# A change to a kernel

A Trainium2 kernel in raw Bass. Each change is traced through the code before it is run; then its result is given, and at the end why.

## The inputs

From the reference program:

~~~python
kernel_name = 'mk_seq_postln_d2_jaxref_r8_f1d74d'
~~~

The reference program's inputs, by name, type and shape:

~~~text
L0_attn_hidden_states: float32 [2, 2048, 128]
L0_attn_conv_w: float32 [128, 4]
L0_attn_Wq: float32 [128, 64]
L0_attn_Wk: float32 [128, 64]
L0_attn_Wv: float32 [128, 128]
L0_attn_Wb: float32 [128, 4]
L0_attn_Wg: float32 [128, 128]
L0_attn_norm_w: float32 [32]
L0_attn_Wo: float32 [128, 128]
L0_ffn_gate_w: float32 [128, 8]
L0_ffn_w1: float32 [8, 128, 512]
L0_ffn_b1: float32 [8, 512]
L0_ffn_w2: float32 [8, 512, 128]
L0_ffn_b2: float32 [8, 128]
L1_attn_wq_w: float32 [128, 128]
L1_attn_wq_b: float32 [128]
L1_attn_wk_w: float32 [128, 128]
L1_attn_wk_b: float32 [128]
L1_attn_wv_w: float32 [128, 128]
L1_attn_wv_b: float32 [128]
L1_attn_wo_w: float32 [128, 128]
L1_attn_wo_b: float32 [128]
L1_ffn_Wr: float32 [128, 8]
L1_ffn_br: float32 [8]
L1_ffn_W1: float32 [8, 128, 256]
L1_ffn_W3: float32 [8, 128, 256]
L1_ffn_W2: float32 [8, 256, 128]
~~~

## The kernel

This version passes the check below. Parts that the changes do not touch are left out, as marked.

~~~python
from contextlib import ExitStack
import concourse.bass as bass
from concourse import mybir
F32 = mybir.dt.float32
U32 = mybir.dt.uint32
I32 = mybir.dt.int32
ALU = mybir.AluOpType
ACT = mybir.ActivationFunctionType
AX = mybir.AxisListType
P = 128
B, L, D = 2, 2048, 128
BLOCKS = B * L // P
PER = BLOCKS // B
H, DK, DV = 4, 16, 32
QK = H * DK
CH = 32
SUB = 16
NC = P // CH
# ... lines 19 to 21 left out
E = 8
EPS = 1e-5
# ... lines 24 to 26 left out
def take(nc, name):
    TAKEN.append(nc.alloc_semaphore(name))
    return TAKEN[-1]
# ... lines 30 to 41 left out
GROUPS = B * PER // 4
# ... lines 43 to 49 left out
def span_of(g):
    at = (g % B) * L + (g // B) * 512
    return slice(at, at + 512)
# ... lines 53 to 69 left out
    to, of = halves(now.rearrange("p (b h) c -> p b h c", b=B)), halves(all_steps)
# ... lines 71 to 74 left out
def stage_project(nc, io, sb):
    with ExitStack() as st:
        def tmp(name, shp):
            return st.enter_context(nc.sbuf_tensor(name, shp, F32))
        def sem(name):
            return take(nc, name)
        def bank(name, shp):
            return st.enter_context(nc.psum_tensor(name, shp, F32))
        x, vk, kq, kqT, gk, gateT, mb, ident = (sb[n] for n in ("r", "vk", "kq", "kqT", "gk", "gateT", "mb", "ident"))
        mask_s, eye, ones_h = sb["mask_s"], sb["eye"], sb["ones_h"]
# ... lines 85 to 88 left out
        sq = own[:, 9 * 256:11 * 256].rearrange("p (n c) -> p n c", n=4)
# ... lines 90 to 99 left out
        wT, b_q, b_k, b_v, b_o, tri, of_j, of_jd, b_qj, S = (sb["l_" + n] for n in (
            "wT", "b_q", "b_k", "b_v", "b_o", "tri", "of_j", "of_jd", "b_qj", "S"))
# ... lines 102 to 107 left out
        x_in, w_in, cw_in = [sem(f"x_in{g}") for g in range(GROUPS)], sem("w_in"), sem("cw_in")
        const, masks = sem("p_const"), sem("p_masks")
        xT_ps, xT_sb, taps, conv_done, h_done = (sem(n) for n in ("xT_ps", "xT_sb", "taps", "conv_done", "h_done"))
        proj, gate_ps, gate_done, squared, tanhed, v_done = (sem(n) for n in ("proj", "gate_ps", "gate_done", "squared", "tanhed", "v_done"))
        sums, guess, root, normed, n_step = (sem(n) for n in ("sums", "guess", "root", "normed", "n_step"))
# ... lines 113 to 119 left out
        with nc.Block() as block:
# ... lines 121 to 158 left out
            def _(pool):
                made = 0
                def keep_where(ap, base, pattern, mult, op=ALU.is_ge, fill=0.0):
                    nonlocal made
                    pool.wait_ge(const, made)
                    pool.affine_select(out=ap, in_=ap, compare_op=op, fill=fill, base=base, pattern=pattern,
                                       channel_multiplier=mult).then_inc(const, 1)
# ... lines 166 to 173 left out
                made = 7
# ... lines 175 to 184 left out
                for ap, base, pattern, mult, at in ((tri2[:, :, :], 0, [[-LC, 2], [0, LC]], 1, 2), (of_head[:, :], 0, [[-DH, NH]], 1, 2),
                                                    (tri2[:, :, :], 0, [[LC, 2], [1, LC]], -1, 3), (of_head[:, :], DH - 1, [[DH, NH]], -1, 4)):
                    pool.wait_ge(l_const, at)
                    pool.affine_select(out=ap, in_=ap, compare_op=ALU.is_ge, fill=0.0, base=base, pattern=pattern,
                                       channel_multiplier=mult).then_inc(l_const, 1)
                pool.memset(S[:, :, 1, 3, 1], 0.0)
                def scale_rows(g):
# ... lines 192 to 194 left out
                    pool.tensor_tensor(gb[:, :, :, :], steps_of(gk, g)[:, :, :, SUB:CH], spread(mb[:, s, :, 1], SUB), ALU.mult).then_inc(a_step, 1)
# ... lines 196 to 200 left out
                for g in range(GROUPS + 2):
# ... lines 202 to 213 left out
                    if 1 <= g <= GROUPS:
                        pool.wait_ge(normed, g)
                        pool.tensor_copy(steps_of(vk, g - 1)[:, :, :, DV:RW], kqn[(g - 1) % 2][:, :, 0, :, 0:DK]).then_inc(k_copied, 1)
# ... lines 217 to 219 left out
            def _(pe):
# ... lines 221 to 269 left out
                pe.wait_ge(w_in, 16 * 5)
# ... lines 271 to 290 left out
            def _(act):
# ... lines 292 to 305 left out
                for g in range(GROUPS + 2):
# ... lines 307 to 314 left out
                    if g < GROUPS:
# ... lines 316 to 318 left out
                        act.activation(sq[:, :, :].rearrange("p (a j) c -> p a j c", a=2), kq_of(g)[:, :, :, 0:QKW], ACT.Square).then_inc(squared, 1)
# ... lines 320 to 324 left out
                        act.activation(th[:, :, :].rearrange("p (a j) h -> p a j h", a=2), kq_of(g)[:, :, :, QKW:QKW + H], ACT.Tanh, scale=0.5).then_inc(tanhed, 1)
                        act.activation(steps_of(vk, g)[:, :, :, 0:DV], psV[:, :, :].rearrange("p n (h c) -> p n h c", h=H), ACT.Copy).then_inc(v_done, 1)
                        act.wait_ge(gate_ps, g + 1)
                        act.activation(gateT[:, span_of(g)], psG[:, :], ACT.Silu).then_inc(gate_done, 1)
# ... lines 329 to 341 left out
            def _(dve):
                def convolve(g):
                    out, b, at = conv[g % 2][:, :], g % B, 512 * (g // B)
# ... lines 345 to 347 left out
                    nc.vector.tensor_scalar(out, xT[:, b, at:at + 512], cw[:, 0:1], None, ALU.mult).then_inc(taps, 1)
# ... lines 349 to 352 left out
                def normalise(g):
                    dve.wait_ge(squared, g + 1)
                    nc.vector.tensor_reduce(n2[:, :], sq[:, :, :].rearrange("p n (h c) -> p (n h) c", c=DK), AX.X, ALU.add).then_inc(sums, 1)
# ... lines 356 to 359 left out
                def scale_kq(g):
                    dve.wait_ge(root, NEWTON * g + NEWTON)
# ... lines 362 to 377 left out
                nc.vector.tensor_reduce(eye[:, :], ident[:, :].rearrange("p (c l) -> p l c", c=NC), AX.X, ALU.add).then_inc(masks, 1)
# ... lines 379 to 409 left out
DH = D // NH
HALF = PER // 2 * P
def half_of(dram, b, u):
    at = b * L + u * HALF
    return dram[at:at + HALF]
# ... lines 415 to 422 left out
def invert_step(eng, m, A, T, prod, step):
# ... lines 424 to 426 left out
    pr = prod[:, 0:H * rows * cols].rearrange("p (h j i) -> p h j i", h=H, j=cols)
    if m:
        eng.wait_ge(step, 2 * m)
# ... lines 430 to 436 stand in the diff
        def sem(name):
            return take(nc, name)
        def bank(name, shp):
            return st.enter_context(nc.psum_tensor(name, shp, F32))
        vk, kq, kqT, gk, mb, tinv, oT = (sb[n] for n in ("vk", "kq", "kqT", "gk", "mb", "tinv", "oT"))
# ... lines 442 to 445 left out
        y0, zz, uw = (tmp(n, [P, B * H * RW + CH]) for n in ("y0", "zz", "uw"))
        on = [tmp(f"on{i}", [P, NC, B, 2 * CH]) for i in range(2)]
        mt, qe = tmp("mt", [P, NC, B, CH]), tmp("qe", [P, B, NC, CH])
        S = tmp("S", [P, NC, B, DV])
        psY = bank("d_psY", [P, 2, 512])
        psC, psS, psO = bank("d_psC", [P, NC, 512]), bank("d_psS", [P, B, DV]), bank("d_psO", [P, B, P])
        vk_in, kq_in, gk_in, y_ps, y_sb, z_ps, z_sb, w_ps, uw_done, c_ps, on_done, qe_done, s_ps, s_sb, o_ps, const = (
# ... lines 453 to 459 stand in the diff
            return slice(c * CH, (c + 1) * CH)
        def key(c):
            return slice(c * CH, c * CH + DK)
# ... lines 463 to 472 left out
        def y_of(bh):
            return slice(nth_of(bh) * RW, (nth_of(bh) + 1) * RW)
        def z_of(bh):
            return slice(HALF_W + nth_of(bh) * RW, HALF_W + (nth_of(bh) + 1) * RW)
        with nc.Block() as block:
            @block.sync
            def _(sp):
                for i in range(2):
                    sp.wait_ge(a_stored[i], 16 * GROUPS // 2)
# ... lines 482 to 484 left out
                for t in range(1, PER):
# ... lines 486 to 489 left out
                    if t == 8:
                        sp.wait_ge(t_stored, 16 * B)
                        for b in range(B):
                            sp.dma_start(tinv[:, b * PER + PER // 2:(b + 1) * PER], half_of(io["t_dram"], b, 1).rearrange("(n p) c -> p n c", p=P)).then_inc(back, 16)
                    if t == 9:
                        sp.dma_start(wo[:, :], io["L0_Wo"][:, :]).then_inc(o_in, 16)
                        for h in range(H):
                            sp.dma_start(nw[h * DV:(h + 1) * DV, :], io["L0_norm_w"].rearrange("(n a) -> n a", a=1)).then_inc(o_in, 16)
                    if t == 10:
                        for to, name in zip(router, ("L0_ffn_gate_w", "L1_ffn_Wr")):
                            sp.dma_start(to[:, :], io[name][:, :]).then_inc(router_in, 16)
                    sp.wait_ge(y_ps, t)
                    sp.dma_start(vk_now[:, :, :].rearrange("p h c -> p (h c)"), vk[:, t].rearrange("p b h c -> p (b h c)")).then_inc(vk_in, 16)
                    sp.wait_ge(z_ps, t)
                    load_now(sp, gk_now[:, :, :], gk[:, t], gk_in)
                    if t >= 2:
                        sp.wait_ge(c_ps, t - 1)
                        load_now(sp, kq_now[:, :, :], kq[:, t - 1], kq_in)
                sp.wait_ge(c_ps, PER - 1)
                load_now(sp, kq_now[:, :, :], kq[:, PER - 1], kq_in)
                sp.wait_ge(kq_in, 48 * PER)
                sp.wait_ge(o_in, 16 * (H + 1))
                sp.wait_ge(router_in, 32)
            @block.gpsimd
            def _(pool):
                pool.wait_ge(first_back, 16 * B)
                for t in range(PER):
                    if t == PER // 2:
                        pool.wait_ge(back, 16 * B)
                    for i, used in ((0, y_ps), (1, w_ps)):
                        if t:
                            pool.wait_ge(used, t)
                        for b in range(B):
                            n = t + b * PER
# ... lines 524 to 532 left out
                        pool.wait_ge(t_set, 1 + H)
                    if t == 1:
                        pool.wait_ge(a_in, 16 * B)
                    if 1 <= t < 6:
# ... lines 537 to 548 stand in the diff
                    for bh in IN_TURN:
                        for c in range(NC):
                            mm = nc.tensor.matmul(psY[row(place(c, bh % H)), side(bh), y_of(bh)], tb[i][:, bh // H, bh % H].rearrange("p s i -> p (s i)")[row(c)],
                                                  right(bh)[row(c)], start=True, stop=True)
# ... lines 553 to 560 left out
                def across(t, start):
# ... lines 562 to 565 left out
                    for bh in IN_TURN:
                        for c in range(NC):
                            at = key(place(c, bh % H))
# ... lines 569 to 575 left out
                def per_chunk(t, b):
# ... lines 577 to 579 left out
                    for h in range(H):
                        bh, at = b * H + h, seat(b * H + h)
# ... lines 582 to 585 left out
                    for h in range(H):
                        bh, at = b * H + h, seat(b * H + h)
# ... lines 588 to 591 left out
                    for h in range(H):
                        bh, at = b * H + h, seat(b * H + h)
# ... lines 594 to 599 left out
                def scan(t, c):
                    if c == 0:
                        pe.wait_ge(qe_done, t + 1)
                    else:
                        pe.wait_ge(s_sb, NC * (t + 1) + c + 1)
# ... lines 605 to 612 left out
                    mm.then_inc(o_ps, 1)
# ... lines 614 to 629 left out
                pe.wait_ge(uw_done, PER)
                per_chunk(PER - 1, 0)
                scan(PER - 2, 3)
                per_chunk(PER - 1, 1)
                for c in range(NC):
                    scan(PER - 1, c)
            @block.scalar
            def _(act):
                def collect(t):
                    act.wait_ge(qe_done, t + 1)
                    act.activation(on[t % 2][:, :, :, :], psC[:, :, 0:B * P].rearrange("p c (b l) -> p c b l", b=B)[:, :, :, RW:RW + 2 * CH], ACT.Copy)\
                        .then_inc(on_done, 1)
                for t in range(PER):
                    act.wait_ge(y_ps, t + 1)
                    if t:
                        act.wait_ge(uw_done, t)
                    act.activation(wide(y0), psY[:, :, 0:HALF_W], ACT.Copy).then_inc(y_sb, 1)
                    act.wait_ge(z_ps, t + 1)
# ... lines 648 to 653 stand in the diff
                def state(t, c):
                    dve.wait_ge(s_ps, NC * t + c + NC)
                    if c == 0:
                        dve.wait_ge(on_done, t + 1)
                    dve.wait_ge(o_ps, NC * t + c + 1)
                    nc.vector.tensor_tensor(S[:, (c + 1) % NC], psS[:, :, :], on[t % 2][:, c, :, 0:CH], ALU.add).then_inc(s_sb, 1)
                def outputs(t):
# ... lines 661 to 667 stand in the diff
                    nc.vector.tensor_tensor(mt[:, :, :, 0:DK], eye[:, 0:DK].unsqueeze(1).unsqueeze(1).broadcast_to([P, NC, B, DK]),
                                            c_out[:, :, :, 0:DK], ALU.subtract)
                    q = kqT[:, t:t + PER + 1:PER, 1].rearrange("p b (c l) -> p c b l", c=NC)
# ... lines 671 to 673 left out
                dve.sem_inc(s_sb, NC + 1)
                for t in range(PER + 1):
                    if t >= 2:
                        for c in range(1, NC):
# ... lines 678 to 681 left out
                    if t < PER:
                        dve.wait_ge(w_ps, t + 1)
                        dve.wait_ge(y_sb, t + 1)
                        nc.vector.tensor_tensor(wide(uw), wide(y0), psY[:, :, 0:HALF_W], ALU.subtract).then_inc(uw_done, 1)
                    if t:
                        state(t - 1, 0)
# ... lines 688 to 694 stand in the diff
        def sem(name):
            return take(nc, name)
# ... lines 697 to 713 stand in the diff
            return t[:, span_of(g)]
        o_flat = oT[:, :, :].rearrange("p b l -> p (b l)")
        SETS = [(0, 2), (2, 4), (4, 6), (6, 7), (7, 8)]
        LAST_OF = {hi - 1: i for i, (lo, hi) in enumerate(SETS)}
        with nc.Block() as block:
            @block.sync
            def _(sp):
                sp.dma_start(w["wa"][:, :, :], io["L0_ffn_w1"].rearrange("e d f -> d e f")).then_inc(w_in, 16)
                sp.dma_start(w["wb"][:, :, :], io["L0_ffn_w2"].rearrange("e (f p) d -> p (e f) d", p=P)).then_inc(w_in, 16)
                sp.dma_start(w["b2"][:, :, :], io["L0_ffn_b2"].unsqueeze(0).broadcast_to([P, E, D])).then_inc(w_in, 16)
                for i, name in enumerate(("L1_ffn_W1", "L1_ffn_W3")):
                    f = io[name].shape[2]
                    sp.dma_start(v["wac"][:, :, i * f:(i + 1) * f], io[name].rearrange("e d f -> d e f")).then_inc(v_in, 16)
# ... lines 727 to 754 stand in the diff
                    act.activation(sd[:, lo:hi], ve[:, lo:hi], ACT.Sqrt).then_inc(rooted, 1)
                def normalise(g):
                    act.wait_ge(stat_done, [i for i, (lo, hi) in enumerate(SETS) if lo <= g < hi][0] + 1)
                    for k in range(4):
                        n = blocks_of(g).start + k
                        ins = act.activation(x[:, n], r[:, n], ACT.Identity, scale=rstd[:, g, k:k + 1], bias=shift[:, g, k:k + 1])
                    ins.then_inc(n_done, 1)
                def copy(g):
                    act.wait_ge(t_ps, g + 1)
# ... lines 764 to 777 stand in the diff
                        normalise(g - 4)
                    if g >= 5:
# ... lines 780 to 790 stand in the diff
                        pe.wait_ge(r_done, g - 1)
                    for k in range(4):
                        mm = nc.tensor.matmul(psO[g % 2][:, k * P:(k + 1) * P], channels(gateT, g)[:, k * P:(k + 1) * P], wn[:, :], start=True, stop=True)
                    mm.then_inc(o_ps, 1)
# ... lines 795 to 800 left out
                    mm.then_inc(t_ps, 1)
                def choose(g):
                    pe.wait_ge(t_sb, g + 1)
# ... lines 804 to 817 stand in the diff
                        turn(g - 3)
# ... lines 819 to 827 stand in the diff
                    nc.vector.tensor_tensor(r[:, s], r[:, s], psO[g % 2][:, :].rearrange("p (k d) -> p k d", k=4), ALU.add).then_inc(r_done, 1)
                def tally(g):
                    dve.wait_ge(r_done, g + 1)
# ... lines 831 to 833 left out
                def spread_of(i):
# ... lines 835 to 843 left out
                    nc.vector.tensor_scalar(m2[:, lo:hi], m2[:, lo:hi], 1.0 / D, EPS, ALU.mult, ALU.add).then_inc(s_step, 1)
# ... lines 845 to 847 left out
                def finish(i):
# ... lines 849 to 851 left out
                    nc.vector.reciprocal(rstd[:, lo:hi], sd[:, lo:hi]).then_inc(s_step, 1)
                    dve.wait_ge(s_step, hi + steps + 1)
                    nc.vector.scalar_tensor_tensor(shift[:, lo:hi], mean[:, lo:hi], -0.5, rstd[:, lo:hi], ALU.mult, ALU.mult).then_inc(stat_done, 1)
# ... lines 855 to 865 stand in the diff
                        finish(LAST_OF[g])
                dve.wait_ge(l_ps, GROUPS)
                nc.vector.tensor_copy(logits[:, :, :].rearrange("p (b n) e -> p b n e", b=B), psL[:, :, :, :])
# ... lines 869 to 874 left out
def newton_dve(dve, y, t, x, done, base):
    for i in range(0, 9, 3):
        if i:
            dve.wait_ge(done, base + i)
        dve.tensor_tensor(t, y, y, ALU.mult).then_inc(done, 1)
        dve.wait_ge(done, base + i + 1)
        dve.scalar_tensor_tensor(t, t, -0.5, x, ALU.mult, ALU.mult).then_inc(done, 1)
        dve.wait_ge(done, base + i + 2)
        dve.scalar_tensor_tensor(y, t, 1.5, y, ALU.add, ALU.mult).then_inc(done, 1)
    dve.wait_ge(done, base + 9)
TILES = (B * L + E * (P - 1)) // P
def stage_single(nc, io, sb, tag, w_in, wa, wb, b2):
    F = io["L0_ffn_w1"].shape[2]
    NF = F // P
    PACK = 8
    WORDS = -(-TILES // PACK)
    ROWS, LEAD, DEEP, WDEEP, LAG = 8, 4, 3, 4, 9
    CUT = 8
    with ExitStack() as st:
        def tmp(name, shp, dt=F32):
            return st.enter_context(nc.sbuf_tensor(f"{tag}_{name}", shp, dt))
        def sem(name):
            return take(nc, f"{tag}_{name}")
        def bank(name, shp):
            return st.enter_context(nc.psum_tensor(f"{tag}_{name}", shp, F32))
# ... lines 900 to 903 left out
        before, ones = tmp("before", [P, P], F16), tmp("ones", [P, P], F16)
# ... lines 905 to 907 left out
        count, ends, first, one = (tmp(n, [P, E]) for n in ("count", "ends", "first", "one"))
# ... lines 909 to 916 left out
        row = [tmp(f"row{i}", [P, XW]) for i in range(ROWS)]
# ... lines 918 to 923 left out
        power, ve, rs = tmp("power", [P, 1]), tmp("ve", [P, TILES]), tmp("rs", [P, TILES])
# ... lines 925 to 927 left out
        const, step, exped, weighed, selected, counted, upto_done, placed, split, hot, hot_col, found, decoded, numbered, packed, read, stored = (sem(n) for n in (
            "const", "step", "exped", "weighed", "selected", "counted", "upto_done", "placed", "split", "hot", "hot_col", "found", "decoded", "numbered", "packed",
            "read", "stored"))
        b1_in, b1_ps, b1_done, y_done, var, spread_of, rooted = (sem(n) for n in ("b1_in", "b1_ps", "b1_done", "y_done", "var", "spread_of", "rooted"))
        up_in = [sem(f"up_in{i}") for i in range(WDEEP)]
        row_in = [sem(f"row_in{i}") for i in range(ROWS)]
        x_ps, x_sb, h_ps, h_done, y_ps, z_done, n_done, sent = (sem(n) for n in (
# ... lines 935 to 938 left out
        def expert(eng, g):
            at = eng.value_load(words[0:1, g // PACK:g // PACK + 1], min_val=0, max_val=2 ** 24 - 1) if g % PACK == 0 else expert.word[eng]
# ... lines 941 to 945 left out
        with nc.Block() as block:
            @block.sync
            def _(sp):
# ... lines 949 to 952 left out
                sp.wait_ge(w_in, 16 * 3)
# ... lines 954 to 967 left out
            def _(pool):
# ... lines 969 to 981 left out
                pool.affine_select(out=before[:, :], in_=before[:, :], compare_op=ALU.is_ge, fill=0.0, base=-1, pattern=[[1, P]],
                                   channel_multiplier=-1)
                pool.affine_select(out=tri[:, :], in_=tri[:, :], compare_op=ALU.is_ge, fill=0.0, base=-1, pattern=[[1, BLOCKS + 1]],
                                   channel_multiplier=-1).then_inc(const, 1)
                for j in range(PACK):
                    pool.wait_ge(const, 2 + j)
                    pool.affine_select(out=pack[:, :], in_=pack[:, :], compare_op=ALU.not_equal, fill=float(E ** j), base=-j,
                                       pattern=[[-PACK, WORDS]], channel_multiplier=1).then_inc(const, 1)
# ... lines 990 to 1004 left out
                def root(g):
                    pool.wait_ge(var, g + 1)
                    pool.tensor_scalar(ve[:, g:g + 1], mv[:, g, 1:2], EPS, None, ALU.add).then_inc(spread_of, 1)
                    pool.wait_ge(spread_of, g + 1)
                    pool.tensor_tensor(rs[:, g:g + 1], ve[:, g:g + 1], power[:, :], ALU.pow).then_inc(rooted, 1)
# ... lines 1010 to 1017 left out
            def _(pe):
# ... lines 1019 to 1059 left out
                pe.wait_ge(w_in, 16 * 3)
# ... lines 1061 to 1072 left out
            def _(act):
# ... lines 1074 to 1082 left out
                def gelu(g):
# ... lines 1084 to 1087 left out
                    for f in range(NF):
                        act.activation(hT[g % DEEP][:, f], psH[g % 3][:, f], ACT.Gelu, bias=b1[:, bass.ds(who * NF + f, 1)]).then_inc(h_done, 1)
# ... lines 1090 to 1098 left out
            def _(dve):
# ... lines 1100 to 1115 left out
                v.reciprocal(xe[:, :, D], den[:, :]).then_inc(weighed, 1)
# ... lines 1117 to 1166 left out
def stage_attend(nc, io, sb, router, br_in):
    C, R = LC, 4
    NJ = NH // R
    UNITS = 2 * R
    G = GROUPS
    with ExitStack() as st:
        def tmp(name, shp):
            return st.enter_context(nc.sbuf_tensor(f"l_{name}", shp, F32))
        def sem(name):
            return take(nc, f"l_{name}")
        def bank(name, shp):
            return st.enter_context(nc.psum_tensor(f"l_{name}", shp, F32))
        xe, ident, slot, logits = sb["xe"], sb["ident"], sb["slot"], sb["logits"]
        wT, b_q, b_k, b_v, b_o, tri, of_j, of_jd, b_qj, vw, S = (sb["l_" + n] for n in (
            "wT", "b_q", "b_k", "b_v", "b_o", "tri", "of_j", "of_jd", "b_qj", "vw", "S"))
        xT, xs, z, oT = tmp("xT", [D, 4, P]), tmp("xs", [D, 4, P]), tmp("z", [P, 4, D]), tmp("oT", [D, 4, 2, C])
# ... lines 1183 to 1197 left out
        a_ps, a_sb, d_ps, d_sb, s_sb, q_half, o_ps, o_sb, y_ps, z_done, stat, var, rooted, inv, shifted, xn_done, t_ps, t_sb, l_ps, l_sb = (sem(n) for n in (
# ... lines 1199 to 1204 left out
        def state_of(g, c):
            at = g // B % 2
# ... lines 1207 to 1213 left out
        with nc.Block() as block:
# ... lines 1215 to 1235 left out
            def _(pe):
# ... lines 1237 to 1287 left out
                def attend(g, k):
# ... lines 1289 to 1298 left out
                    for j in range(NJ):
                        for r in range(R):
                            for ch in range(2):
                                at = 4 * DH * (1 + NJ * r + j) - DH * j
# ... lines 1303 to 1389 left out
                def root(g):
                    act.wait_ge(var, g + 1)
                    act.activation(sd[:, :], ve[:, :], ACT.Sqrt).then_inc(rooted, 1)
# ... lines 1393 to 1492 left out
def stage_chain(nc, io, sb, tag, v_in, br_in, wac, wb):
# ... lines 1494 to 1503 left out
    with ExitStack() as st:
        def tmp(name, shp, dt=F32):
            return st.enter_context(nc.sbuf_tensor(f"{tag}_{name}", shp, dt))
        def sem(name):
            return take(nc, f"{tag}_{name}")
        def sems(name, n=2):
            return [sem(f"{name}{i}") for i in range(n)]
        def bank(name, shp):
            return st.enter_context(nc.psum_tensor(f"{tag}_{name}", shp, F32))
# ... lines 1513 to 1523 left out
        before, ones = tmp("before", [P, P], F16), tmp("ones", [P, P], F16)
        tri = tmp("tri", [BLOCKS, BLOCKS + 1])
        upto = tmp("upto", [BLOCKS, BLOCKS + 1, PAIRS], F16)
        n_of, ends, first, one, here = (tmp(n, [P, PAIRS]) for n in ("n_of", "ends", "first", "one", "here"))
# ... lines 1528 to 1537 left out
        row = flat_row[:, 0:BLOCKS * XW].rearrange("p (t c) -> p t c", c=XW)
# ... lines 1539 to 1542 left out
        power, ve, rs, shift = tmp("power", [P, 1]), *(tmp(n, [P, BLOCKS]) for n in ("ve", "rs", "shift"))
# ... lines 1544 to 1571 left out
        with nc.Block() as block:
# ... lines 1573 to 1588 left out
            def _(pool):
                pool.iota(rank[:, :], pattern=[[-1, E]], base=E, channel_multiplier=0, allow_small_or_imprecise_dtypes=True)
                at = 0
                pool.memset(holds[:, :, :], 0.0).then_inc(const, 1)
                for a in range(E - 1):
                    n, base = E - 1 - a, E * (E - a)
                    pool.iota(pair_no[:, at:at + n], pattern=[[1 if a % 2 else -1, n]], base=base + 1 if a % 2 else base + n,
                              channel_multiplier=0, allow_small_or_imprecise_dtypes=True)
# ... lines 1597 to 1611 left out
                pool.affine_select(out=before[:, :], in_=before[:, :], compare_op=ALU.is_ge, fill=0.0, base=-1, pattern=[[1, P]],
                                   channel_multiplier=-1)
                pool.affine_select(out=tri[:, :], in_=tri[:, :], compare_op=ALU.is_ge, fill=0.0, base=-1, pattern=[[1, BLOCKS + 1]],
                                   channel_multiplier=-1).then_inc(const, 1)
                held, at = holds[:, :, :].rearrange("p e q -> p (e q)"), 0
# ... lines 1617 to 1643 left out
                def root(t):
                    pool.wait_ge(var, t + 1)
                    pool.tensor_scalar(ve[:, t:t + 1], mv[:, t, 1:2], EPS, None, ALU.add).then_inc(rooted, 1)
                    pool.wait_ge(rooted, 2 * t + 1)
                    pool.tensor_tensor(rs[:, t:t + 1], ve[:, t:t + 1], power[:, :], ALU.pow).then_inc(rooted, 1)
                    pool.wait_ge(rooted, 2 * t + 2)
                    pool.tensor_scalar(shift[:, t:t + 1], mv[:, t, 0:1], rs[:, t:t + 1], -1.0, ALU.mult, ALU.mult).then_inc(shifted, 1)
# ... lines 1651 to 1656 left out
                at = 0
# ... lines 1658 to 1667 left out
            def _(pe):
# ... lines 1669 to 1716 left out
                pe.wait_ge(v_in, 16 * 3)
# ... lines 1718 to 1730 left out
            def _(act):
# ... lines 1732 to 1734 left out
                def gate(i):
                    act.wait_ge(h_ps, i + 1)
                    if i >= 2:
                        act.wait_ge(h_done, i - 1)
                    act.activation(pre[i % 2][:, :, :], psH[i % 3][:, 0:NF], ACT.Silu).then_inc(silu, 1)
                def normalise(t):
                    act.wait_ge(shifted, t + 1)
                    act.activation(row[:, t, 0:D], row[:, t, 0:D], ACT.Identity, scale=rs[:, t:t + 1], bias=shift[:, t:t + 1]).then_inc(n_done, 1)
# ... lines 1743 to 1755 left out
            def _(dve):
# ... lines 1757 to 1787 left out
                v.reciprocal(rcp[:, :], den[:, :]).then_inc(recip, 1)
# ... lines 1789 to 1831 left out
                def add(i, at, t):
# ... lines 1833 to 1836 left out
                    v.scalar_tensor_tensor(z, psY[i % 3][:, 0:D], flat_row[:, bass.ds(t * XW + at + D, 1)], z, ALU.mult, ALU.add).then_inc(z_done, 1)
# ... lines 1838 to 1841 left out
                dve.wait_ge(v_in, 16 * 3)
# ... lines 1843 to 1856 left out
def build(nc, io):
# ... lines 1858 to 1860 left out
    with ExitStack() as ctx:
        def keep(name, shp):
            return ctx.enter_context(nc.sbuf_tensor(name, shp, F32))
        sb = {"ident": keep("ident", [P, P]), "r": keep("r", [P, BLOCKS, D])}
        io["outs0"] = nc.dram_tensor("outs0_dram", [TILES * P, D], F32, kind="Internal").ap()
        io["xe_dram"] = nc.dram_tensor("xe_dram", [B * L, XW], F32, kind="Internal").ap()
        sb["spare"], sb["ones_h"] = keep("spare", [P, 2 * B * L]), keep("ones_h", [P, H])
        for n, shp in (("wT", [D, 4, D]), ("b_q", [D, 1]), ("b_k", [D, 1]), ("b_v", [P, D]), ("b_o", [P, D]), ("tri", [P, LC]), ("of_j", [P, 4]),
# ... lines 1869 to 1876 stand in the diff
                return steps.enter_context(nc.sbuf_tensor(name, shp, F32))
            sb["vk"], sb["kq"], sb["gk"] = step("vk", [P, PER, B, H, RW]), step("kq", [P, PER, B, H, RW]), step("gk", [P, PER, B, H, CH])
            sb["kqT"], sb["mb"] = step("kqT", [P, BLOCKS, 2, P]), step("mb", [P, BLOCKS, H, 2])
            sb["mask_s"], sb["eye"] = step("mask_s", [P, 2]), step("eye", [P, CH])
# ... lines 1881 to 1888 stand in the diff
        sb["xe"], sb["logits"] = keep("xe", [P, BLOCKS, XW]), keep("logits", [P, BLOCKS, E])
# ... lines 1890 to 1896 stand in the diff
            stage_single(nc, io, sb, "e0", w_in, **w)
            give_back(nc, (v_in,))
            br_in = take(nc, "br_in")
            stage_attend(nc, io, sb, router[1], br_in)
        give_back(nc, (v_in, br_in))
        stage_chain(nc, io, sb, "e1", v_in, br_in, **v)
# ... lines 1903 to 1907 left out
    arrays, io = {}, {}
# ... lines 1909 to 1912 left out
        io[short] = nc.dram_tensor(f"in_{name}", a.shape, mybir.dt.from_np(a.dtype), kind="ExternalInput").ap()
# ... lines 1914 to 1917 left out
~~~

## The check

Each version is built for the chip and then run in the instruction-level simulator with its race detector on. The run must end, and the outputs must be finite and agree with the reference within bounds. A version can fail by a data race, a semaphore race, a deadlock, NaN or inf, wrong values, a read of memory that it has not written, or a refusal by the build. The simulator fills memory that was never written with NaN and refuses most reads of bytes that still belong to an earlier tile.

## Change 1, to the kernel above

~~~diff
--- before.py
+++ after.py
@@ -430,7 +430,9 @@
     eng.tensor_tensor(pr, a_view[:, :, m:m + 1, m + 1:].broadcast_to(shape), t_view[:, :, 0:cols, m:m + 1].broadcast_to(shape), ALU.mult).then_inc(step, 1)
     eng.wait_ge(step, 2 * m + 1)
     eng.tensor_tensor(t_view[:, :, 0:cols, m + 1:], t_view[:, :, 0:cols, m + 1:], pr, ALU.subtract).then_inc(step, 1)
-def stage_delta(nc, io, sb, a_stored, first_back, router, router_in, o_in):
+SQUARE_AT = (7, 8, 11, 12, 15)
+GATES_AHEAD = B * ((PER - 2 - 6) // 4 + 1)
+def stage_delta(nc, io, sb, a_stored, first_back, router, router_in, o_in, gated, squared):
     with ExitStack() as st:
         def tmp(name, shp):
             return st.enter_context(nc.sbuf_tensor(name, shp, F32))
@@ -453,7 +455,9 @@
             sem(n) for n in ("vk_in", "kq_in", "gk_in", "y_ps", "y_sb", "z_ps", "z_sb", "w_ps", "uw_done", "c_ps", "on_done",
                              "qe_done", "s_ps", "s_sb", "o_ps", "d_const"))
         passed, ones_set = sem("passed"), sem("ones_set")
-        wo, nw, ones_b, eps = (sb[n] for n in ("wo", "nw", "ones_b", "eps"))
+        wo, nw, pick, lift, eps, ones_h, gateT = (sb[n] for n in ("wo", "nw", "pick", "lift", "eps", "ones_h", "gateT"))
+        o_flat, warm = oT[:, :, :].rearrange("p b l -> p (b l)"), tmp("warm", [P, 1])
+        out_done = sem("out_done")
         a_in, t_set, i_step, t_stored, back = (sem(n) for n in ("j_a_in", "j_t_set", "j_step", "j_t_stored", "j_back"))
         expanded = [sem(f"expanded{i}") for i in range(2)]
         def row(c):
@@ -537,12 +541,21 @@
                         for m in range(3 * t - 3, 3 * t):
                             invert_step(pool, m, A, T, prod, i_step)
                     if t == 7:
-                        pool.memset(eps[:, :], EPS)
-                        pool.memset(ones_b[:, :], 0.0).then_inc(ones_set, 1)
-                        pool.wait_ge(ones_set, 1)
-                        for h in range(H):
-                            pool.memset(ones_b[h * DV:(h + 1) * DV, h * DV:(h + 1) * DV], 1.0 / DV).then_inc(ones_set, 1)
-                        pool.wait_ge(ones_set, 1 + H)
+                        pool.memset(eps[:, :], EPS).then_inc(ones_set, 1)
+                        pool.memset(pick[:, :], 0.0).then_inc(ones_set, 1)
+                        pool.memset(lift[:, :, :, :], 1.0).then_inc(ones_set, 1)
+                        pool.wait_ge(ones_set, 3)
+                        pool.tensor_copy(pick[:, 7 * H:8 * H], ones_h[:, :]).then_inc(ones_set, 1)
+                        pool.affine_select(out=lift[:, :, :, :], in_=lift[:, :, :, :], compare_op=ALU.is_ge, fill=0.0, base=0,
+                                           pattern=[[CH * DV, NC], [H * DV, 2], [1, P]], channel_multiplier=-DV).then_inc(ones_set, 1)
+                        pool.wait_ge(ones_set, 5)
+                        pool.affine_select(out=lift[:, :, :, :], in_=lift[:, :, :, :], compare_op=ALU.is_ge, fill=0.0, base=DV - 1,
+                                           pattern=[[-CH * DV, NC], [-H * DV, 2], [-1, P]], channel_multiplier=DV).then_inc(ones_set, 1)
+                        pool.wait_ge(ones_set, 6)
+                    if t % 4 == 2 and t >= 6:
+                        pool.wait_ge(out_done, t - 2)
+                        for g in range(B * (t - 6) // 4, B * (t - 6) // 4 + B):
+                            pool.tensor_tensor(gateT[:, span_of(g)], o_flat[:, span_of(g)], gateT[:, span_of(g)], ALU.mult).then_inc(gated, 1)
             @block.tensor
             def _(pe):
                 def apply(i, right, done):
@@ -648,6 +661,13 @@
                     act.activation(wide(zz), psY[:, :, HALF_W:2 * HALF_W], ACT.Copy, scale=mask_s[:, 1:2]).then_inc(z_sb, 1)
                     if t:
                         collect(t - 1)
+                    if t == 9:
+                        act.wait_ge(ones_set, 6)
+                        act.activation(warm[:, :], eps[:, :], ACT.Sqrt)
+                    if t in SQUARE_AT:
+                        g = SQUARE_AT.index(t)
+                        act.wait_ge(gated, g + 1)
+                        act.activation(o_flat[:, span_of(g)], o_flat[:, span_of(g)], ACT.Square).then_inc(squared, 1)
                 collect(PER - 1)
             @block.vector
             def _(dve):
@@ -661,7 +681,7 @@
                     dve.wait_ge(o_ps, NC * t + 2 * NC - 1)
                     nc.vector.tensor_tensor(oT[:, :, t * P:(t + 1) * P].rearrange("p b (c l) -> p b c l", c=NC),
                                             psO[:, :, :].rearrange("p b (c l) -> p b c l", c=NC),
-                                            on[t % 2][:, :, :, CH:2 * CH].rearrange("p c b l -> p b c l"), ALU.add)
+                                            on[t % 2][:, :, :, CH:2 * CH].rearrange("p c b l -> p b c l"), ALU.add).then_inc(out_done, 1)
                 def turns(t):
                     dve.wait_ge(c_ps, t + 1)
                     c_out = psC[:, :, 0:B * P].rearrange("p c (b l) -> p c b l", b=B)
@@ -688,7 +708,7 @@
                 for c in range(1, NC):
                     state(PER - 1, c)
                 outputs(PER - 1)
-def stage_close_delta(nc, io, sb, w, v, router, w_in, v_in, router_in, o_in):
+def stage_close_delta(nc, io, sb, w, v, router, w_in, v_in, gated, squared):
     with ExitStack() as st:
         def tmp(name, shp):
             return st.enter_context(nc.sbuf_tensor(name, shp, F32))
@@ -697,17 +717,16 @@
         def bank(name, shp):
             return st.enter_context(nc.psum_tensor(name, shp, F32))
         oT, gateT, r, ident, x = (sb[n] for n in ("oT", "gateT", "r", "ident", "x"))
-        wo, nw, ones_b, eps, logits = (sb[n] for n in ("wo", "nw", "ones_b", "eps", "logits"))
+        wo, nw, pick, lift, eps, logits = (sb[n] for n in ("wo", "nw", "pick", "lift", "eps", "logits"))
         wn = tmp("c_wn", [H * DV, D])
-        sq, xs = ([tmp(f"c_{n}{i}", [P, 512]) for i in range(2)] for n in ("sq", "xs"))
-        rs = [tmp(f"c_rs{i}", [P, 512]) for i in range(3)]
+        xs = [tmp(f"c_xs{i}", [P, 512]) for i in range(2)]
+        rs = tmp("c_rs", [P, GROUPS // 2, P])
         stats = tmp("c_stats", [P, GROUPS, 4, 6])
         mean, gap, m2, ve, sd, rstd, shift = (tmp(f"c_{n}", [P, GROUPS, 4]) for n in ("mean", "gap", "m2", "ve", "sd", "rstd", "shift"))
-        warm = tmp("c_warm", [P, 1])
         psB, psO, psT = ([bank(f"c_ps{n}{i}", [P, 512]) for i in range(2)] for n in ("B", "O", "T"))
-        psL = bank("c_psL", [P, B, PER, E])
-        squared, gated, b_ps, b_root, b_inv, scaled, o_ps, r_done, wn_done = (sem(f"c_{n}") for n in (
-            "squared", "gated", "b_ps", "b_root", "b_inv", "scaled", "o_ps", "r_done", "wn_done"))
+        psL, psM = bank("c_psL", [P, B, PER, E]), bank("c_psM", [P, GROUPS // 2, P])
+        m_ps, m_root, m_inv, b_ps, scaled, o_ps, r_done, wn_done = (sem(f"c_{n}") for n in (
+            "m_ps", "m_root", "m_inv", "b_ps", "scaled", "o_ps", "r_done", "wn_done"))
         s_step, ve_done, rooted, stat_done, n_done, t_ps, t_sb, l_ps = (sem(f"c_{n}") for n in (
             "s_step", "ve_done", "rooted", "stat_done", "n_done", "t_ps", "t_sb", "l_ps"))
         def channels(t, g):
@@ -727,28 +746,18 @@
                 sp.dma_start(v["wb"][:, :, :], io["L1_ffn_W2"].rearrange("e (f p) d -> p (e f) d", p=P)).then_inc(v_in, 16)
             @block.gpsimd
             def _(pool):
-                def gate(g):
+                for g in range(GATES_AHEAD, GROUPS):
                     pool.tensor_tensor(channels(gateT, g), channels(o_flat, g), channels(gateT, g), ALU.mult).then_inc(gated, 1)
-                def scale(g):
-                    pool.wait_ge(gated, g + 1)
-                    pool.wait_ge(b_inv, g + 1)
-                    pool.tensor_tensor(channels(gateT, g), channels(gateT, g), rs[g % 3][:, :], ALU.mult).then_inc(scaled, 1)
-                gate(0)
-                for g in range(GROUPS):
-                    if g + 1 < GROUPS:
-                        gate(g + 1)
-                    scale(g)
+                pool.wait_ge(b_ps, GROUPS)
+                pool.memset(sb["l_S"][:, :, 1, 3, 1], 0.0)
             @block.scalar
             def _(act):
                 def square(g):
-                    if g >= 2:
-                        act.wait_ge(b_ps, g - 1)
-                    act.activation(sq[g % 2][:, :], channels(o_flat, g), ACT.Square).then_inc(squared, 1)
-                def root(g):
-                    act.wait_ge(b_ps, g + 1)
-                    if g >= 3:
-                        act.wait_ge(scaled, g - 2)
-                    act.activation(rs[g % 3][:, :], psB[g % 2][:, :], ACT.Sqrt, bias=eps[:, 0:1]).then_inc(b_root, 1)
+                    act.wait_ge(gated, g + 1)
+                    act.activation(channels(o_flat, g), channels(o_flat, g), ACT.Square).then_inc(squared, 1)
+                def root(i):
+                    act.wait_ge(m_ps, i + 1)
+                    act.activation(rs[:, i], psM[:, i], ACT.Sqrt, bias=eps[:, 0:1]).then_inc(m_root, 1)
                 def deviation(i):
                     lo, hi = SETS[i]
                     act.wait_ge(ve_done, i + 1)
@@ -764,14 +773,14 @@
                     if g >= 2:
                         act.wait_ge(l_ps, g - 1)
                     act.activation(xs[g % 2][:, :], psT[g % 2][:, :], ACT.Copy).then_inc(t_sb, 1)
-                act.activation(warm[:, :], eps[:, :], ACT.Sqrt)
-                square(0)
-                square(1)
+                square(5)
+                root(0)
+                square(6)
+                square(7)
+                root(1)
                 for g in range(GROUPS + 5):
-                    if g < GROUPS:
-                        root(g)
-                        if g + 2 < GROUPS:
-                            square(g + 2)
+                    if g in (1, 3):
+                        root(2 + g // 2)
                     if g >= 3 and g - 3 in LAST_OF:
                         deviation(LAST_OF[g - 3])
                     if 4 <= g < GROUPS + 4:
@@ -780,11 +789,22 @@
                         copy(g - 5)
             @block.tensor
             def _(pe):
-                def squares(g):
-                    pe.wait_ge(squared, g + 1)
+                def means(i):
+                    pe.wait_ge(squared, 2 * i + 2)
+                    if i:
+                        pe.wait_ge(m_root, i)
+                    for j in range(2):
+                        for k in range(4):
+                            mm = nc.tensor.matmul(psM[k * CH:(k + 1) * CH, i], pick[:, (7 - j) * H:(7 - j) * H + CH],
+                                                  channels(o_flat, 2 * i + j)[:, k * P:(k + 1) * P], start=j == 0, stop=j == 1)
+                    mm.then_inc(m_ps, 1)
+                def spread_rows(g):
+                    pe.wait_ge(m_inv, g // 2 + 1)
                     if g >= 2:
-                        pe.wait_ge(b_root, g - 1)
-                    nc.tensor.matmul(psB[g % 2][:, :], ones_b[:, :], sq[g % 2][:, :], start=True, stop=True).then_inc(b_ps, 1)
+                        pe.wait_ge(scaled, g - 1)
+                    for k in range(4):
+                        mm = nc.tensor.matmul(psB[g % 2][:, k * P:(k + 1) * P], lift[:, k, g % 2], rs[:, g // 2], start=True, stop=True)
+                    mm.then_inc(b_ps, 1)
                 def output(g):
                     pe.wait_ge(scaled, g + 1)
                     if g >= 2:
@@ -804,14 +824,18 @@
                     for k in range(4):
                         mm = nc.tensor.matmul(psL[:, g % B, 4 * (g // B) + k], xs[g % 2][:, k * P:(k + 1) * P], router[0][:, :], start=True, stop=True)
                     mm.then_inc(l_ps, 1)
-                squares(0)
-                squares(1)
+                means(0)
+                means(1)
+                spread_rows(0)
+                spread_rows(1)
                 pe.wait_ge(wn_done, 1)
                 for g in range(GROUPS + 4):
+                    if g in (0, 2):
+                        means(2 + g // 2)
                     if g < GROUPS:
                         output(g)
                     if g + 2 < GROUPS:
-                        squares(g + 2)
+                        spread_rows(g + 2)
                     if g >= 4:
                         choose(g - 4)
                     if 3 <= g < GROUPS + 3:
@@ -819,9 +843,13 @@
             @block.vector
             def _(dve):
                 steps = 0
-                def inverse(g):
-                    dve.wait_ge(b_root, g + 1)
-                    nc.vector.reciprocal(rs[g % 3][:, :], rs[g % 3][:, :]).then_inc(b_inv, 1)
+                def inverse(i):
+                    dve.wait_ge(m_root, i + 1)
+                    nc.vector.reciprocal(rs[:, i], rs[:, i]).then_inc(m_inv, 1)
+                def scale(g):
+                    dve.wait_ge(gated, g + 1)
+                    dve.wait_ge(b_ps, g + 1)
+                    nc.vector.tensor_tensor(channels(gateT, g), channels(gateT, g), psB[g % 2][:, :], ALU.mult).then_inc(scaled, 1)
                 def residual(g):
                     s = blocks_of(g)
                     dve.wait_ge(o_ps, g + 1)
@@ -855,11 +883,15 @@
                     steps += 1
                 nc.vector.tensor_scalar(wn[:, :], wo[:, :], nw[:, 0:1], None, ALU.mult).then_inc(wn_done, 1)
                 inverse(0)
+                scale(0)
                 inverse(1)
+                scale(1)
                 for g in range(GROUPS):
+                    if g in (0, 2):
+                        inverse(2 + g // 2)
                     residual(g)
                     if g + 2 < GROUPS:
-                        inverse(g + 2)
+                        scale(g + 2)
                     tally(g)
                     if g in LAST_OF:
                         spread_of(LAST_OF[g])
@@ -1869,8 +1901,9 @@
                        ("of_jd", [P, 4 * DH]), ("b_qj", [P, 4]), ("S", [P, B, 2, 4, 2, 4 * DH])):
             sb["l_" + n] = keep("l_" + n, shp)
         sb["oT"], sb["gateT"] = sb["spare"][:, 0:B * L].rearrange("p (b l) -> p b l", b=B), sb["spare"][:, B * L:2 * B * L]
-        for n, shp in (("wo", [H * DV, D]), ("nw", [P, 1]), ("ones_b", [P, P]), ("eps", [P, 1])):
+        for n, shp in (("wo", [H * DV, D]), ("nw", [P, 1]), ("pick", [P, CH + 7 * H]), ("eps", [P, 1])):
             sb[n] = keep(n, shp)
+        sb["lift"] = sb["l_S"][:, :, :, :, :, :].rearrange("p a b c d e -> p (a b c d e)").rearrange("p (k j c) -> p k j c", k=NC, j=2)
         router = [keep(f"router{i}", [D, E]) for i in range(2)]
         with ExitStack() as steps:
             def step(name, shp):
@@ -1881,8 +1914,8 @@
             sb["tinv"] = step("tinv", [P, BLOCKS, H * SUB])
             sb["vk_now"], sb["kq_now"], sb["gk_now"] = step("vk_now", [P, B * H, RW]), step("kq_now", [P, B * H, RW]), step("gk_now", [P, B * H, CH])
             made = stage_project(nc, io, sb)
-            router_in, o_in = take(nc, "router_in"), take(nc, "o_in")
-            stage_delta(nc, io, sb, *made, router, router_in, o_in)
+            router_in, o_in, gated, squared = (take(nc, n) for n in ("router_in", "o_in", "o_gated", "o_squared"))
+            stage_delta(nc, io, sb, *made, router, router_in, o_in, gated, squared)
         F0, F1 = io["L0_ffn_w1"].shape[2], io["L1_ffn_W1"].shape[2]
         w = {"wa": keep("wa", [D, E, F0]), "wb": keep("wb", [P, E * (F0 // P), D]), "b2": keep("b2", [P, E, D])}
         v = {"wac": keep("wac", [D, E, 2 * F1]), "wb": keep("vb", [P, E * (F1 // P), D])}
@@ -1890,7 +1923,7 @@
         sb["x"], sb["br1"] = sb["xe"][:, :, 0:D], keep("br1", [P, E])
         sb["slot"] = ctx.enter_context(nc.sbuf_tensor("slot", [P, BLOCKS], U32))
         w_in, v_in = (take(nc, n) for n in ("m_w_in", "m_v_in"))
-        stage_close_delta(nc, io, sb, w, v, router, w_in, v_in, router_in, o_in)
+        stage_close_delta(nc, io, sb, w, v, router, w_in, v_in, gated, squared)
         give_back(nc, (w_in, v_in))
         with ExitStack() as att:
             sb["l_vw"] = [att.enter_context(nc.sbuf_tensor(f"l_vw{i}", [P, 4, NH + 1, 4 * DH], F32)) for i in range(2)]
~~~

### Trace

1. The hunks in order.
   - Constants: `SQUARE_AT`, `GATES_AHEAD`; `stage_delta` gains `gated, squared`.
   - `stage_delta` names: `pick`, `lift`, `ones_h`, `gateT`, `o_flat`, `warm`, semaphore `out_done`.
   - Pool at `t == 7` builds `pick` and `lift`; at t % 4 == 2 it gates groups.
   - ACT gains a warm-up Sqrt and in-place squares of `o_flat`.
   - DVE `outputs` increments `out_done`.
   - `stage_close_delta`: `sq` goes, `rs` becomes [P,4,P], bank `psM` and semaphores `m_ps`, `m_root`, `m_inv` arrive.
   - Close Pool gates only the last groups and re-zeroes part of `l_S`; ACT does `square`/`root(i)`; PE does `means`/`spread_rows`; DVE does `inverse(i)`/`scale(g)`.
   - Build: `ones_b` is replaced by `pick`; `lift` is a view of `l_S`; two semaphores are taken before `stage_delta`.

2. Constants. B=2, PER=16, GROUPS=8. `GATES_AHEAD` = 2*((16-2-6)//4+1) = 6. The Pool trips are t=6 (groups 0,1), t=10 (2,3), t=14 (4,5), which is six gates. Close does 6 and 7, so `gated` ends at 8. `SQUARE_AT` has five entries and close squares 5, 6, 7, so `squared` ends at 8.

3. Is o ready at each gate? At t=6 the wait is `out_done` >= 4, meaning outputs 0..3, columns 0:512 of each batch. `span_of(0)` is 0:512 and `span_of(1)` is 2048:2560. At t=14 the wait is 12, and groups 4,5 cover blocks 8..11. Exact.

4. Can this wait deadlock? Pool at t needs `outputs(t-3)`. The DVE loop runs states of t-2 when `t >= 2`; the call line of `outputs` is left out, but its place there fits the final `outputs(PER - 1)`. That puts `outputs(t-3)` in DVE trip t-1. PE's tail has `scan(PER - 2, 3)` after `uw_done, PER`, so scan(t-3,3) belongs to PE trip t-1, fed by Pool expansions of earlier trips. ACT at t=7 waits `gated` 1 from Pool t=6; at t=15 it waits 5 from Pool t=14. The producer is always an earlier trip.

5. In-place Square: it overwrites `o_flat` of group g after `gated` >= g+1, when the gate has read it. `outputs` writes other columns afterwards. Ordered.

6. `ones_set`: three memsets, wait 3, copy and select give 5, wait 5, select gives 6. The in-place steps on `lift` and the copy into `pick` each sit behind a wait. ACT at t=9 waits 6 before reading `eps`. `warm` has no reader.

7. `lift` size: `l_S` is B*2*4*2*4*DH = 128*DH. `of_j` [P,4] and R=4 suggest NH=16, DH=8, hence 1024 = NC*2*P. It fits the rearrange. The two selects keep c + 128j + 1024k - 32p in 0..31, so p = 32k + 4j + c//32.

8. `pick` is 32+28 = 60 wide with `ones_h` at 28:32. For j=0 the slice is 28:60 and heads land in rows 0..3; for j=1 it is 24:56 and they land in rows 4..7. Row 32k+4j+h matches step 7. The other rows give 0, the root is sqrt(EPS), the reciprocal about 316, and `lift` is zero there. No infinity.

9. What values does `ones_h` hold? They must be 1/DV on the rows of each head, as `ones_b` held. Its writer is in left-out lines, so this rests on nothing printed; `stage_project` does unpack it, and it is kept outside `steps`, so the bytes survive into `stage_delta`.

10. PSUM accumulation in `means`: j is the outer loop, k the inner. Starts for k=0..3 fall in four different 32-partition quadrants; by the Trainium skill's page on PSUM, a first matmul clears bits over the bank in only the quadrants written, so four open groups coexist. The j=1 matmuls then add. The starts of the next i clear bits of finished columns, not data. All 128 rows of `psM[:, i]` are written.

11. Banks: six full ones, `psL` at 1 KiB and `psM` at 2 KiB make eight even when padded. Unpadded, `psM` starts at 13 KiB and each 512-byte `psM[:, i]` stays in one bank. Would PE writing `psL` meet ACT reading `psM`? `choose(0)` waits `t_sb` 1 from `copy(0)`, issued after `root(3)` on ACT, and the copy's own input `t_ps` comes later still. Apart in time.

12. `psM` between PE and ACT: `means(i)` waits `m_root` >= i, so the previous root has read before the next write. `psB[g%2]`: `spread_rows(g)` waits `scaled` >= g-1, which is `scale(g-2)`. Both hold.

13. Close-stage order, first trips. ACT: square5, root0 (m_ps 1), square6, square7, root1. PE: means0 (squared 2), means1 (squared 4, m_root 1), spread 0 and 1 (m_inv 1). DVE: inverse0, scale0, inverse1, scale1. PE g=0: means2 needs squared 6 and m_root 2, both reachable. ACT g=1: root2. DVE g=0: inverse2, residual0, scale2 with b_ps 3 from PE g=0.

14. Middle trips. DVE g=1 ends in `finish(0)`, which needs ACT's `deviation(0)` at ACT g=4, behind `root(3)` at g=3. That needs means3 at PE g=2, which needs only m_root 3 and squared 8; PE g=1 needs scaled 2 and m_inv 2. No cycle. PE g=2 spread4 needs m_inv 3 and scaled 3, both from DVE g=0. PE g=4 spread6 needs m_inv 4, from DVE g=2's inverse3. DVE g=3's `finish(1)` needs ACT g=6, past `copy(0)`, whose `turn(0)` is PE g=3; that needs scaled 4 from DVE g=1.

15. Last trips. DVE g=5's `scale(7)` needs b_ps 8 from PE g=5, which needs scaled 6 from DVE g=3. `finish(2)` needs ACT g=8, past `copy(2)`, with `turn(2)` in PE g=5. The chain drains.

16. Removed waits: Pool's `scale` waited on `gated` and `b_inv`; DVE's now waits `gated` and `b_ps`, and `b_ps` implies `m_inv`. `router_in`/`o_in` are drained by SP in `stage_delta`, and no removed close line used them.

17. `l_S` was zeroed at `[:, :, 1, 3, 1]` in `stage_project` and then overwritten by `lift`. Close Pool waits `b_ps` 8, after every `lift` read, then restores the same slice before `stage_attend`. The printed code zeroes only that slice.

18. Operand rules: Pool touches no PSUM; DVE `scale` has one PSUM input; `pick` is smaller than `ones_b`, and close drops buffers, so space shrinks apart from 4 bytes for `warm`.

19. Weighing. The riskiest access is `lift` on top of `l_S`, closed by `pool.wait_ge(b_ps, GROUPS)` and the memset. The open point is the unseen content of `ones_h`; if it were 1 rather than 1/DV the values would be wrong. Nothing printed shows a fault, so a pass is expected.

Verdict before the run: it passes the check (chance of passing: 85 in 100).

### Result

The version passed the check.

## Why change 1 passed

A near version failed with a data race:

~~~text
PsumBankConflict: PSUM bank conflict (core 0): PE WRITE(c_psB0) and the earlier PE WRITE(c_psB0) both use PSUM bank 0, partitions 0-31, and nothing orders them: the earlier instruction is PE instruction #4845 and engine PE is only synchronized with PE instructions through #4836. PSUM collision: two Tensor Engine matmuls from different row tiles (stationary operands at SBUF partitions 0 and 32, tiling mode 32x128) write the same PSUM bank quadrant (partitions 0-127 and 0-127) without ordering. The PE array runs different row tiles of one tiling mode concurrently; on trn2 this is NRT error 1004 (PSUM_COLLISION) at 4 or more fp32 columns per matmul and silently wrong sums at 1-2 columns.
[cut]
~~~

From that version to this one (the hunks that bear on the fault; 3 others are left out):

~~~diff
--- before.py
+++ after.py
@@ -548,12 +544,12 @@
                         pool.memset(eps[:, :], EPS).then_inc(ones_set, 1)
                         pool.memset(pick[:, :], 0.0).then_inc(ones_set, 1)
-                        pool.memset(lift[:, :, :], 1.0).then_inc(ones_set, 1)
+                        pool.memset(lift[:, :, :, :], 1.0).then_inc(ones_set, 1)
                         pool.wait_ge(ones_set, 3)
                         pool.tensor_copy(pick[:, 7 * H:8 * H], ones_h[:, :]).then_inc(ones_set, 1)
-                        pool.affine_select(out=lift[0:CH], in_=lift[0:CH], compare_op=ALU.is_ge, fill=0.0, base=0,
-                                           pattern=[[P, 2], [1, P]], channel_multiplier=-DV).then_inc(ones_set, 1)
+                        pool.affine_select(out=lift[:, :, :, :], in_=lift[:, :, :, :], compare_op=ALU.is_ge, fill=0.0, base=0,
+                                           pattern=[[CH * DV, NC], [H * DV, 2], [1, P]], channel_multiplier=-DV).then_inc(ones_set, 1)
                         pool.wait_ge(ones_set, 5)
-                        pool.affine_select(out=lift[0:CH], in_=lift[0:CH], compare_op=ALU.is_ge, fill=0.0, base=DV - 1,
-                                           pattern=[[-P, 2], [-1, P]], channel_multiplier=DV).then_inc(ones_set, 1)
+                        pool.affine_select(out=lift[:, :, :, :], in_=lift[:, :, :, :], compare_op=ALU.is_ge, fill=0.0, base=DV - 1,
+                                           pattern=[[-CH * DV, NC], [-H * DV, 2], [-1, P]], channel_multiplier=DV).then_inc(ones_set, 1)
                         pool.wait_ge(ones_set, 6)
                     if t % 4 == 2 and t >= 6:
@@ -753,4 +749,6 @@
                 for g in range(GATES_AHEAD, GROUPS):
                     pool.tensor_tensor(channels(gateT, g), channels(o_flat, g), channels(gateT, g), ALU.mult).then_inc(gated, 1)
+                pool.wait_ge(b_ps, GROUPS)
+                pool.memset(sb["l_S"][:, :, 1, 3, 1], 0.0)
             @block.scalar
             def _(act):
@@ -806,6 +804,5 @@
                         pe.wait_ge(scaled, g - 1)
                     for k in range(4):
-                        at = slice(k * CH, (k + 1) * CH)
-                        mm = nc.tensor.matmul(psB[g % 2][:, k * P:(k + 1) * P], lift[at, g % 2], rs[at, g // 2], start=True, stop=True)
+                        mm = nc.tensor.matmul(psB[g % 2][:, k * P:(k + 1) * P], lift[:, k, g % 2], rs[:, g // 2], start=True, stop=True)
                     mm.then_inc(b_ps, 1)
                 def output(g):
@@ -1907,5 +1904,5 @@
         for n, shp in (("wo", [H * DV, D]), ("nw", [P, 1]), ("pick", [P, CH + 7 * H]), ("eps", [P, 1])):
             sb[n] = keep(n, shp)
-        sb["lift"] = sb["l_S"][:, 0, 0].rearrange("p c d e -> p (c d e)").rearrange("p (j c) -> p j c", j=2)
+        sb["lift"] = sb["l_S"][:, :, :, :, :, :].rearrange("p a b c d e -> p (a b c d e)").rearrange("p (k j c) -> p k j c", k=NC, j=2)
         router = [keep(f"router{i}", [D, E]) for i in range(2)]
         with ExitStack() as steps:
~~~

The riskiest place is `spread_rows`. Its four matmuls go back to back into one bank, `psB[g % 2]`, at columns `k * P` onward, with no semaphore between them. The near version took `lift[at, g % 2]` and `rs[at, g // 2]` with `at` one 32-partition slice per `k`. Each matmul therefore sat in its own row tile while writing all 128 PSUM partitions. The message names stationary operands at partitions 0 and 32 writing `c_psB0`: likely k=0 and k=1. Disjoint columns do not help. The rule, in the message and in the Trainium skill on PSUM, is that different row tiles must not write one bank and quadrant at once.

This version reads `lift[:, k, g % 2]` and `rs[:, g // 2]`, contracting over all 128 partitions. All four matmuls use the same rows, and matmuls of one row tile complete in order. The zeros in `lift` do the selecting that the slice did: only p = 32k + 4j + c//32 is nonzero.

The price is a `lift` of 1024 columns, the whole of `l_S`, against 256 before. That covers the slice which `stage_project` zeroed. `pool.wait_ge(b_ps, GROUPS)` and the memset after it restore that slice once every `lift` read is done. No run of this version without that memset is shown; the near version had none, but its smaller `lift` left that slice alone.

On a chip. No chip run of this version is shown, and a pass in the simulator leaves that open.

The trace in hindsight. The forecast was right. Steps 7, 8, 10, 12 and 17 carried it: the shape and support of `lift`, the quadrants in `means`, the reuse of `psB` and the restored `l_S` slice.

There is a gap. Steps 10 and 12 never ask whether the four matmuls of one `spread_rows` call share a row tile, which is where the near version failed; the full-partition operands were not named as the protection.

Step 9 left the content of `ones_h` to left-out lines; the passing values settle that its scale suits the check. Step 7's NH=16 and DH=8 were inferred, and the build's acceptance of the rearrange fits 1024 columns. Step 4 placed `outputs` by inference; the run ended, so its wait closes.

To carry over. Slices of 32 partitions make separate row tiles, which may not write one bank quadrant at the same time.
